# A change to a kernel

A Trainium2 kernel in raw Bass. Each change is traced through the code before it is run; then its result is given, and at the end why.

## The inputs

The reference program's inputs, by name, type and shape:

~~~text
x: float32 [32, 128, 128]
ctx_1024: float32 [32, 128, 128]
L0_xattn_Wq: float32 [128, 128]
L0_xattn_bq: float32 [128]
L0_xattn_Wk: float32 [128, 128]
L0_xattn_bk: float32 [128]
L0_xattn_Wv: float32 [128, 128]
L0_xattn_bv: float32 [128]
L0_xattn_Wo: float32 [128, 128]
L0_xattn_bo: float32 [128]
L0_ffn_Win: float32 [128, 64]
L0_ffn_bin_: float32 [64]
L0_ffn_W1: float32 [64, 16]
L0_ffn_b1: float32 [64, 16]
L0_ffn_W2: float32 [64, 16]
L0_ffn_b2: float32 [64]
L0_ffn_Wout: float32 [64, 128]
L0_ffn_bout: float32 [128]
L1_xattn_ln_gamma: float32 [128]
L1_xattn_ln_beta: float32 [128]
L1_xattn_w_q: float32 [128, 1024]
L1_xattn_w_kv: float32 [128, 2048]
L1_xattn_w_out: float32 [1024, 128]
L1_xattn_b_out: float32 [128]
L1_xattn_gate: float32 [1]
L1_ffn_Wg: float32 [128, 8]
L1_ffn_bg: float32 [8]
L1_ffn_W1: float32 [8, 128, 512]
L1_ffn_b1: float32 [8, 512]
L1_ffn_W2: float32 [8, 512, 128]
L1_ffn_b2: float32 [8, 128]
~~~

## The kernel

This version passes the check below. Parts that the changes do not touch are left out, as marked.

~~~python
from contextlib import ExitStack
import concourse.bass as bass
from concourse import mybir
F32 = mybir.dt.float32
F32R = mybir.dt.float32r
F16 = mybir.dt.float16
I32 = mybir.dt.int32
U32 = mybir.dt.uint32
ALU = mybir.AluOpType
ACT = mybir.ActivationFunctionType
AX_X = mybir.AxisListType.X
P = 128
B = 32
J = 4
G = B // J
N = J * P
TOPK = 32
BLANK = -3.0e38
M, INNER = 64, 16
HT = M * INNER // P
HEADS, DH = 16, 64
QUADS = HEADS // 4 * J
E, HID = 8, 512
HC = HID // P
LN_EPS = 1e-5
GATE_EPS = 1e-12
LEAD = 1
A_PH, B_PH, C_PH = range(3)
C_NORM, D_NORM = 2 * G, 3 * G
class Own:
    def __init__(self, eng, sem, gone_by):
        self.eng, self.sem, self.gone_by = eng, sem, gone_by
        self.base, self.n, self.i, self.per, self.first = 0, 0, 0, 0, 0
    def loop(self, i, first, per):
        self.base += self.n
        self.i, self.first, self.per, self.n = i, first, per, 0
    def end_loop(self, rounds):
        assert self.n == self.per, f"{self.n} marks in a round, {self.per} said"
        self.base += rounds * self.per
        self.i, self.per, self.first, self.n = 0, 0, 0, 0
    def did(self, ins):
        ins.then_inc(self.sem, 1)
        self.n += 1
    def after(self):
        self.eng.wait_ge(self.sem, self.i * self.per + (self.base - self.first * self.per + self.n))
    def after_apart(self):
        self.after()
        self.eng.sem_inc(self.gone_by, 1)
def build(nc, t, out):
    with ExitStack() as ctx:
        def sb(name, shape, dt=F32):
            return ctx.enter_context(nc.sbuf_tensor(name, shape, dt))
        def sem(name):
            return ctx.enter_context(nc.semaphore(name))
        x_all = sb("x_all", [P, G, N])
# ... lines 56 to 60 left out
        x32 = sb("x32", [P, N])
# ... lines 62 to 67 left out
        hid = sb("hid", [P, 8, N])
# ... lines 69 to 110 left out
        c32 = sb("c32", [P, N])
# ... lines 112 to 123 left out
        hhi, hlo = h16[:, 0, :, :], h16[:, 1, :, :]
        wg = sb("wg", [P, E])
# ... lines 126 to 129 left out
        lg = sb("lg", [P, J, E])
        lmax = sb("lmax", [P, J])
        ge = sb("ge", [P, J, E])
        gs = sb("gs", [P, J])
        gr = sb("gr", [P, J])
        g8 = sb("g8", [P, J, 8])
        gi = sb("gi", [P, J, 8], U32)
        gif = sb("gif", [P, J, 8])
        gm = sb("gm", [P, 2, J, E])
        gw = sb("gw", [P, J, E])
        gT = ctx_raw[0:E, :]
        acc = c32
        zb = vp[:, :, :].rearrange("p j n -> p (j n)").rearrange("p (k n) -> p k n", n=N)
        w1_raw = sb("w1_raw", [P, HID])
        w2_raw = sb("w2_raw", [P, HC, P])
        vflat = vp[:, :, :].rearrange("p j n -> p (j n)")
        wq_raw = vflat[:, 0:1024]
        wkv_raw = vflat[:, 1024:3072]
        wo_raw = vflat[:, 3072:4096].rearrange("p (a n) -> p a n", n=P)
        qflat = qp[:, :, :].rearrange("p h n -> p (h n)")
# ... lines 150 to 153 left out
        ps = ctx.enter_context(nc.psum_tensor("ps", [P, 8, N], F32))
# ... lines 155 to 159 left out
        ctx_kept = sem("ctx_kept")
# ... lines 161 to 164 left out
        pool_own = sem("pool_own")
        pool_own2 = sem("pool_own2")
# ... lines 167 to 172 left out
        xn_ok = sem("xn_ok")
        xn_turned = sem("xn_turned")
        x32_ok = sem("x32_ok")
        xsplit_ok = sem("xsplit_ok")
        ctx_turned = sem("ctx_turned")
        ctxA_ok = sem("ctxA_ok")
        x_done = [sem(f"x_done{p}") for p in range(3)]
        a_q, a_k, a_v, a_s, a_t, a_o = map(sem, ("a_q", "a_k", "a_v", "a_s", "a_t", "a_o"))
        a_qe, a_ke, a_ve, a_se, a_te = map(sem, ("a_qe", "a_ke", "a_ve", "a_se", "a_te"))
        a_first = sem("a_first")
        a_exp = sem("a_exp")
        a_p = sem("a_p")
        b_z, b_r, b_o = map(sem, ("b_z", "b_r", "b_o"))
        c_fed, c_qe, c_ve, c_s, c_max = map(sem, ("c_fed", "c_qe", "c_ve", "c_s", "c_max"))
        c_exp, c_norm, c_t, c_te, c_pv = map(sem, ("c_exp", "c_norm", "c_t", "c_te", "c_pv"))
        c_csplit, c_c32 = sem("c_csplit"), sem("c_c32")
        d_lg, d_lgs, d_ex, d_gate, d_gt, d_gte, d_b2, d_init = map(
            sem, ("d_lg", "d_lgs", "d_ex", "d_gate", "d_gt", "d_gte", "d_b2", "d_init"))
        d_h = sem("d_h")
        d_l1, d_g, d_l2, d_comb, d_store = map(sem, ("d_l1", "d_g", "d_l2", "d_comb", "d_store"))
        SIGNALS = {
            "pe": (xn_turned, ctx_turned, a_q, a_k, a_v, a_s, a_t, a_o, b_z, b_o, c_fed, c_s, c_t, c_pv,
                   d_lg, d_gt, d_b2, d_l1, d_l2),
            "act": (x32_ok, ctxA_ok, a_qe, a_ke, a_ve, a_se, a_te, a_exp, b_r, c_qe, c_exp, c_te, d_ex, d_g),
            "dve": (xn_ok, xsplit_ok, a_first, a_p, c_ve, c_max, c_norm, c_csplit, d_lgs, d_gate, d_gte,
                    d_init, d_comb, d_h, *x_done),
            "pool": (c_c32, e_split, ctx_kept, xb_ok),
        }
        def start(eng, who):
            for s in SIGNALS[who]:
                eng.sem_inc(s, LEAD)
        NW0, NROWS, NLW = 4, 23, 3
        def grp(a, i):
            return a[:, bass.ds(i, 1), :].rearrange("p a n -> p (a n)")
        def blk(a, j):
            return a[:, P * j:P * (j + 1)]
        def bank(b):
            return ps[:, b, :]
        def groups(eng, step):
            with eng.Fori(0, G - 1) as i:
                step(i, False)
            step(G - 1, True)
        FEEDS = []
# ... lines 216 to 219 left out
        NF = len(FEEDS)
        def q_before(f):
            return sum(kind == "q" for kind, _, _ in FEEDS[:f])
        SETUP_BANKS = (0, 1, 6)
        def four_heads(w, s):
            return w[:, :].rearrange("p (g a o n) -> p g a o n", g=2, a=4, o=2)[:, s % 4 // 2, :, s % 2, :]
        TURN = 7
# ... lines 227 to 232 left out
            def load(i):
                sp.dma_start(grp(x_all, i).rearrange("p (j d) -> p j d", j=J),
                             x_v[:, bass.ds(i, 1), :, :].rearrange("t a j d -> t (a j) d")).then_inc(ld_x, 16)
                if not isinstance(i, int):
                    sp.wait_ge(ctx_turned, LEAD + i)
                    sp.sem_inc(gone_by, 1)
                sp.dma_start(ctx_raw[:, :].rearrange("p (j d) -> p j d", j=J),
                             c_v[:, bass.ds(i, 1), :, :].rearrange("t a j d -> t (a j) d")).then_inc(ld_ctx, 16)
            def load_expert(e):
                sp.wait_ge(e_split, LEAD + e)
                sp.sem_inc(gone_by, 1)
                sp.dma_start(w1_raw[:, :].unsqueeze(1),
                             t["L1_ffn_W1"].rearrange("e p h -> p e h")[:, bass.ds(e, 1), :]).then_inc(ld_e, 16)
                sp.dma_start(w2_raw[:, :, :],
                             t["L1_ffn_W2"].rearrange("e (c p) n -> p e c n", p=P)[:, bass.ds(e, 1), :, :]
                             .rearrange("p a c n -> p (a c) n")).then_inc(ld_e, 16)
                sp.wait_ge(ld_e, 32 * e + 32)
                sp.sem_inc(gone_by, 1)
# ... lines 251 to 253 left out
            def row(a):
                return a.rearrange("(a n) -> a n", a=1)
# ... lines 256 to 306 left out
        def _(pool):
            start(pool, "pool")
            pool.memset(ident[:, :], 0.0).then_inc(pool_own, 1)
            pool.iota(iota_i[:, :], pattern=[[1, E]], base=0, channel_multiplier=0).then_inc(pool_own, 1)
            pool.wait_ge(pool_own, 2)
            pool.affine_select(out=ident[:, :], in_=ident[:, :], compare_op=ALU.not_equal, fill=1.0, base=0,
                               pattern=[[-1, P]], channel_multiplier=1).then_inc(ident_ok, 1)
            pool.tensor_copy(iota[:, :], iota_i[:, :]).then_inc(ident_ok, 1)
            def add_bias(i, count, bias):
                pool.wait_ge(xn_ok, LEAD + count)
                x = grp(x_all, i).rearrange("p (j d) -> p j d", j=J)
                pool.tensor_tensor(x, x, bias[:, :].unsqueeze(1).to_broadcast([P, J, P]), ALU.add).then_inc(xb_ok, 1)
            def keep_ctx(i):
                pool.wait_ge(ctxA_ok, LEAD + i + 1)
                pool.tensor_copy(grp(ctxT_all, i), ctxA).then_inc(ctx_kept, 1)
            def split_expert(e):
                pool.wait_ge(ld_e, 32 * e + 32)
                w = w1hi[:, :].rearrange("p (e h) -> p e h", e=E)[:, bass.ds(e, 1), :]
                l = w1lo[:, :].rearrange("p (e h) -> p e h", e=E)[:, bass.ds(e, 1), :]
                w2 = w2hi[:, :, :].rearrange("p (e c) n -> p e (c n)", e=E)[:, bass.ds(e, 1), :]
                l2 = w2lo[:, :, :].rearrange("p (e c) n -> p e (c n)", e=E)[:, bass.ds(e, 1), :]
                raw, raw2 = w1_raw[:, :].unsqueeze(1), w2_raw[:, :, :].rearrange("p c n -> p (c n)").unsqueeze(1)
                pool.tensor_copy(w, raw).then_inc(pool_own, 1)
                pool.tensor_copy(w2, raw2).then_inc(pool_own, 1)
                pool.wait_ge(pool_own, 2 * e + 4)
                pool.tensor_tensor(l, raw, w.bitcast(F32), ALU.subtract).then_inc(pool_own2, 1)
                pool.tensor_tensor(l2, raw2, w2, ALU.subtract).then_inc(e_split, 1)
            def a_step(g):
                keep_ctx(g + 1)
                add_bias(g + 1, 2 * g + 2, boA)
                if isinstance(g, int):
                    pool.wait_ge(set_dve, 12)
                add_bias(g, 2 * g + 3, boB)
            keep_ctx(0)
            add_bias(0, 1, boA)
            a_step(0)
            with pool.Fori(0, G - 2) as i:
                a_step(i + 1)
                split_expert(i)
            add_bias(G - 1, 2 * G, boB)
            split_expert(G - 2)
            split_expert(G - 1)
            pool.wait_ge(ctx_kept, LEAD + G)
            for j in range(J):
                pool.tensor_copy(blk(c32, j), ctxT_all[:, 0, P * j:P * (j + 1)]).then_inc(c_c32, 1)
            with pool.Fori(0, G - 1) as i:
                add_bias(i, C_NORM + 1 + i, boC)
                for j in range(J):
                    pool.wait_ge(c_s, LEAD + QUADS * i + 4 * j + 4)
                    pool.tensor_copy(blk(c32, j), blk(grp(ctxT_all, i + 1), j)).then_inc(c_c32, 1)
            add_bias(G - 1, C_NORM + G, boC)
        @block.tensor
        def _(pe):
            start(pe, "pe")
            def turn(dst, src, n=P, mark=None):
                ins = pe.transpose(dst, src, ident[0:n, 0:n])
                if mark is not None:
                    ins.then_inc(mark, 1)
            def split_mm(dst, wh, wl, ah, al, mark=None):
                pe.matmul(dst, wh, ah, start=True, stop=False)
                pe.matmul(dst, wh, al, start=False, stop=False)
                ins = pe.matmul(dst, wl, ah, start=False, stop=True)
                if mark is not None:
                    ins.then_inc(mark, 1)
            def turn_x(n, *free):
                pe.wait_ge(xn_ok, LEAD + n + 1)
                pe.wait_ge(x32_ok, LEAD + n)
                for s, v in free:
                    pe.wait_ge(s, LEAD + v)
                for j in range(J):
                    turn(blk(bank(TURN), j), blk(xn, j), mark=xn_turned if j == J - 1 else None)
            def turn_ctx(i, x_count):
                pe.wait_ge(ld_ctx, 16 * i + 16)
                pe.wait_ge(x32_ok, LEAD + x_count)
                for j in range(J):
                    turn(blk(bank(TURN), j), blk(ctx_raw, j), mark=ctx_turned if j == J - 1 else None)
# ... lines 383 to 414 left out
            def a_back(g):
                pe.wait_ge(a_p, LEAD + J * g + J)
                pe.wait_ge(x_done[A_PH], LEAD + J * g)
                for j in range(J):
                    turn(blk(bank(6), j), blk(eA, j), mark=a_t if j == J - 1 else None)
                pe.wait_ge(a_te, LEAD + g + 1)
                pe.wait_ge(a_ve, LEAD + g + 1)
                for j in range(J):
                    ins = pe.matmul(blk(bank(6), j), blk(ptA, j), blk(vA, j), start=True, stop=True)
                ins.then_inc(a_o, 1)
            def b_hidden(i):
                pe.wait_ge(xsplit_ok, LEAD + i + 1)
                for k in range(HT):
                    pe.wait_ge(b_r, LEAD + HT * i + max(k - 1, 0))
                    w = slice(P * k, P * (k + 1))
                    split_mm(bank(k % 2), wzhi[:, w], wzlo[:, w], xhi[:, :], xlo[:, :], mark=b_z)
            def b_out(i, js):
                if js[0] == 0:
                    pe.wait_ge(b_r, LEAD + HT * i + HT)
                    pe.wait_ge(x_done[B_PH], LEAD + i)
                for j in js:
                    for k in range(HT):
                        ins = pe.matmul(blk(bank(2), j), blk(zb[:, k, :], j), w2o[:, k, :],
                                        start=(k == 0), stop=(k == HT - 1))
                if js[-1] == J - 1:
                    ins.then_inc(b_o, 1)
            def ahead(g, more):
                if more:
                    turn_x(2 * g + 1)
                    turn_ctx(g + 1, 2 * g + 2)
                    a_front(g + 1, 2 * g + 2)
                    turn_x(2 * g + 2, (ctxA_ok, g + 2))
                else:
                    turn_x(2 * g + 1)
            def ab_step(i, more=True):
                b_hidden(i)
                b_out(i, (0, 1))
                a_back(i + 1)
                b_out(i, (2, 3))
                ahead(i + 1, more)
# ... lines 455 to 488 left out
            def c_step(i, first=False, last=False, tail=False):
                def feed_bank(f):
                    if f < 2:
                        pe.wait_ge(c_ve, LEAD + QUADS * i)
                        pe.wait_ge(c_qe, LEAD + 16 * i)
                    else:
                        kind, s, a = FEEDS[f - 2]
                        if kind == "q":
                            pe.wait_ge(c_qe, LEAD + 16 * i + q_before(f - 2) + 1)
                        else:
                            pe.wait_ge(c_ve, LEAD + QUADS * i + s + 1)
                    return bank(4 + f % 2)
                def feed_q(f):
                    b = feed_bank(f)
                    _, s, a = FEEDS[f]
                    c = slice(0, N // 2) if s < 8 else slice(N // 2, N)
                    for k in range(2):
                        h = 4 * (s % 4) + 2 * a + k
                        w = slice(P * h, P * (h + 1))
                        split_mm(b[:, N // 2 * k:N // 2 * (k + 1)], mhi[:, w], mlo[:, w], xhi[:, c], xlo[:, c],
                                 mark=c_fed if k else None)
                def feed_v(f):
                    b = feed_bank(f)
                    _, s, _ = FEEDS[f]
                    j, q = s // 4, s % 4
                    if q == 0:
                        pe.wait_ge(c_csplit, LEAD + J * i + j + 1)
                    w = slice(N * q, N * (q + 1))
                    split_mm(b, blk(chi, j), blk(clo, j), vohi[:, w], volo[:, w], mark=c_fed)
                def scores(s):
                    j, q = s // 4, s % 4
                    if q == 0:
                        pe.wait_ge(c_c32, LEAD + J * i + j + 1)
                    if j % 2 == 0:
                        pe.wait_ge(c_qe, LEAD + 16 * i + 8 * (j // 2) + 2 * q + 2)
                    pe.wait_ge(c_exp, LEAD + QUADS * i + (max(s - 1, 0) if first else s - 1))
                    for a in range(4):
                        ins = pe.matmul(blk(bank(s % 2), a), blk(qp[:, 4 * q + a, :], j % 2), blk(c32, j),
                                        start=True, stop=True)
                    ins.then_inc(c_s, 1)
                def turn_p(u):
                    pe.wait_ge(c_norm, LEAD + QUADS * i + u + 1)
                    pe.wait_ge(c_te, LEAD + QUADS * i + (max(u - 1, 0) if first else u - 1))
                    for a in range(4):
                        turn(blk(bank(2 + u % 2), a), blk(pr[:, u % 4, :], a), mark=c_t if a == 3 else None)
                def attend(u):
                    j, q = u // 4, u % 4
                    pe.wait_ge(c_te, LEAD + QUADS * i + u + 1)
                    pe.wait_ge(c_ve, LEAD + QUADS * i + u + 1)
                    if q == 0:
                        pe.wait_ge(x_done[C_PH], LEAD + J * i + j)
                    for a in range(4):
                        h = 4 * q + a
                        ins = pe.matmul(bank(6)[:, 0:P], blk(pt[:, u % 2, :], a), blk(vp[:, j % 2, :], h),
                                        start=(h == 0), stop=(h == HEADS - 1))
                    ins.then_inc(c_pv, 1)
                if not tail:
                    pe.wait_ge(xsplit_ok, LEAD + G + i + 1)
                for s in range(QUADS, QUADS + 4) if tail else range(QUADS):
                    if s < QUADS:
# ... lines 549 to 558 left out
            pe.wait_ge(x_done[B_PH], LEAD + G)
            c_step(0, first=True)
            with pe.Fori(1, G - 1) as i:
                c_step(i)
            c_step(G - 1, last=True)
            c_step(G - 1, tail=True)
            def d_step(i, last):
                def layer1(e):
                    for c in range(HC):
                        if e == 0:
                            pe.wait_ge(d_g, LEAD + E * HC * i)
                        else:
                            pe.wait_ge(d_g, LEAD + E * HC * i + HC * (e - 1) + c + 1)
                        w = slice(HID * e + P * c, HID * e + P * (c + 1))
                        split_mm(bank(c), w1hi[:, w], w1lo[:, w], xhi[:, :], xlo[:, :], mark=d_l1)
                def layer2(e):
                    pe.wait_ge(d_h, LEAD + E * i + e + 1)
                    pe.wait_ge(d_comb, LEAD + E * i + max(e - 1, 0))
                    for j in range(J):
                        for c in range(HC):
                            k, w = HC * (e % 2) + c, HC * e + c
                            dst = blk(bank(4 + e % 2), j)
                            pe.matmul(dst, blk(hhi[:, k, :], j), w2hi[:, w, :], start=(c == 0), stop=False)
                            pe.matmul(dst, blk(hhi[:, k, :], j), w2lo[:, w, :], start=False, stop=False)
                            ins = pe.matmul(dst, blk(hlo[:, k, :], j), w2hi[:, w, :], start=False, stop=(c == HC - 1))
                    ins.then_inc(d_l2, 1)
                pe.wait_ge(x32_ok, LEAD + D_NORM + i + 1)
                pe.wait_ge(d_init, LEAD + i)
                for j in range(J):
                    ins = pe.matmul(bank(6)[:, E * j:E * (j + 1)], blk(x32, j), wg[:, :], start=True, stop=True)
                ins.then_inc(d_lg, 1)
                pe.wait_ge(xsplit_ok, LEAD + 2 * G + i + 1)
                for s in range(E + 2):
                    if s < E:
                        layer1(s)
                    if s == 2:
                        pe.wait_ge(d_gate, LEAD + i + 1)
                        for j in range(J):
                            ins = pe.transpose(bank(6)[0:E, P * j:P * (j + 1)], gw[:, j, :], ident[:, :])
                        ins.then_inc(d_gt, 1)
                    if s == 6 and not last:
                        turn_x(D_NORM + 1 + i)
                    if s >= 2:
                        layer2(s - 2)
                    if s == 2:
                        pe.wait_ge(d_gte, LEAD + i + 1)
                        for j in range(J):
                            ins = pe.matmul(blk(bank(6), j), gT[:, P * j:P * (j + 1)], b2e[:, :], start=True, stop=True)
                        ins.then_inc(d_b2, 1)
            pe.wait_ge(x_done[C_PH], LEAD + B)
            pe.wait_ge(c_te, LEAD + QUADS * G)
            groups(pe, d_step)
        @block.scalar
        def _(act):
            start(act, "act")
            def empty_turn(n, aff, *freed):
                act.wait_ge(xn_turned, LEAD + n + 1)
                for s, v in freed:
                    act.wait_ge(s, LEAD + v)
                if aff:
                    act.activation(x32[:, :], bank(TURN), ACT.Identity, scale=cols[:, VC + 2:VC + 3],
                                   bias=cols[:, VC + 3:VC + 4]).then_inc(x32_ok, 1)
                else:
                    act.activation(x32[:, :], bank(TURN), ACT.Copy).then_inc(x32_ok, 1)
            def empty_ctx(g):
                act.wait_ge(ctx_turned, LEAD + g + 1)
                act.wait_ge(a_v, LEAD + g)
                act.wait_ge(a_k, LEAD + g)
                act.wait_ge(ctx_kept, LEAD + g)
                act.activation(ctxA, bank(TURN), ACT.Copy).then_inc(ctxA_ok, 1)
            act.wait_ge(set_pe, 1)
            act.activation(w0T[:, :, :].rearrange("p a n -> p (a n)"), bank(0)[:, 0:3 * P], ACT.Copy).then_inc(set_act, 1)
            act.wait_ge(set_pe, 2)
            act.activation(cols[:, 0:B1C + 32], bank(1)[:, 0:B1C + 32], ACT.Copy).then_inc(set_act, 1)
            act.wait_ge(ld_rows, 16 * NROWS)
            act.activation(tgate[:, :], gate[:, :], ACT.Tanh).then_inc(act_own, 1)
            act.wait_ge(set_pe, 3)
            act.activation(wvo[:, :], blk(bank(2), 0), ACT.Copy).then_inc(set_act, 1)
            def a_front(g):
                act.wait_ge(a_q, LEAD + g + 1)
                act.wait_ge(a_s, LEAD + g)
                act.activation(qA, bank(3), ACT.Identity, bias=cols[:, VC:VC + 1]).then_inc(a_qe, 1)
                act.wait_ge(a_k, LEAD + g + 1)
                act.activation(kA, bank(3), ACT.Identity, bias=cols[:, VC + 1:VC + 2]).then_inc(a_ke, 1)
                act.wait_ge(a_s, LEAD + g + 1)
                act.wait_ge(a_exp, LEAD + g)
                act.activation(sA, bank(5), ACT.Copy, scale=P ** -0.5).then_inc(a_se, 1)
                act.wait_ge(a_v, LEAD + g + 1)
                act.wait_ge(a_o, LEAD + g)
                act.activation(vA, bank(4), ACT.Copy).then_inc(a_ve, 1)
            def a_exps(g):
                act.wait_ge(a_first, LEAD + g + 1)
                act.wait_ge(a_se, LEAD + g + 1)
                act.wait_ge(a_t, LEAD + g)
                for j in range(J):
                    ins = act.activation(blk(eA, j), blk(sA, j), ACT.Exp, bias=negA[:, j:j + 1])
                ins.then_inc(a_exp, 1)
            def a_turned(g):
                act.wait_ge(a_t, LEAD + g + 1)
                act.wait_ge(a_o, LEAD + g)
                act.activation(ptA, bank(6), ACT.Copy).then_inc(a_te, 1)
            def b_hidden(i, ks):
                act.wait_ge(b_o, LEAD + i)
                for k in ks:
                    act.wait_ge(b_z, LEAD + HT * i + k + 1)
                    act.activation(zb[:, k, :], bank(k % 2), ACT.Relu, bias=cols[:, CC + k:CC + k + 1]).then_inc(b_r, 1)
            def ahead(g, more, *freed):
                if more:
                    empty_turn(2 * g + 1, False, (xsplit_ok, g))
                    empty_ctx(g + 1)
                    a_front(g + 1)
                    empty_turn(2 * g + 2, False, (a_q, g + 2), *freed)
                else:
                    empty_turn(2 * g + 1, False, (xsplit_ok, g), *freed)
            def ab_step(i, more=True):
                b_hidden(i, range(0, 4))
                a_exps(i + 1)
                b_hidden(i, range(4, HT))
                a_turned(i + 1)
                ahead(i + 1, more, (b_z, HT * i + HT))
# ... lines 679 to 686 left out
            for s in range(8):
# ... lines 688 to 691 left out
                else:
                    act.activation(four_heads(vohi, s), src, ACT.Copy, scale=tgate[:, 0:1]).then_inc(act_own, 1)
            a_exps(0)
            a_turned(0)
# ... lines 696 to 700 left out
            empty_turn(C_NORM, True, (b_z, HT * G), (xsplit_ok, G))
            def c_step(i, first=False, last=False, tail=False):
                for s in range(QUADS, QUADS + 3) if tail else range(QUADS):
                    for f, (kind, fs, a) in enumerate(FEEDS):
                        if fs == s and kind == "q":
                            h = 4 * (s % 4) + 2 * a
                            act.wait_ge(c_fed, LEAD + NF * i + f + 1)
                            act.activation(qp[:, h:h + 2, :].rearrange("p h n -> p (h n)"), bank(4 + f % 2),
                                           ACT.Copy).then_inc(c_qe, 1)
                    u = s - 1
                    if u < QUADS and (u >= 0 or not first):
                        act.wait_ge(c_max, LEAD + QUADS * i + u + 1)
                        if u >= 4 or not first:
                            act.wait_ge(c_t, LEAD + QUADS * i + u - 3)
                        for a in range(4):
                            ins = act.activation(blk(pr[:, u % 4, :], a), blk(bank(u % 2), a), ACT.Exp, scale=-1.0,
                                                 bias=nmax[:, u % 4, a:a + 1], accum_out=psums[:, u % 4, a:a + 1])
                        ins.then_inc(c_exp, 1)
                    u = s - 3
                    if u < QUADS and (u >= 0 or not first):
                        act.wait_ge(c_t, LEAD + QUADS * i + u + 1)
                        if u >= 2 or not first:
                            act.wait_ge(c_pv, LEAD + QUADS * i + u - 1)
                        act.activation(pt[:, u % 2, :], bank(2 + u % 2), ACT.Copy).then_inc(c_te, 1)
                    if s == 12:
                        empty_turn(C_NORM + 1 + i, not last, (c_fed, NF * i + 27))
            c_step(0, first=True)
            with act.Fori(1, G - 1) as i:
                c_step(i)
            c_step(G - 1, last=True)
            c_step(G - 1, tail=True)
            def d_step(i, last):
                act.wait_ge(d_lgs, LEAD + i + 1)
                act.activation(ge[:, :, :], lg[:, :, :], ACT.Exp).then_inc(d_ex, 1)
                for e in range(E):
                    act.wait_ge(d_h, LEAD + E * i + max(e - 1, 0))
                    for c in range(HC):
                        act.wait_ge(d_l1, LEAD + E * HC * i + HC * e + c + 1)
                        act.activation(hid[:, HC * (e % 2) + c, :], bank(c), ACT.Gelu,
                                       bias=cols[:, B1C + HC * e + c:B1C + HC * e + c + 1]).then_inc(d_g, 1)
                if not last:
                    empty_turn(D_NORM + 1 + i, False, (d_l1, E * HC * i + E * HC))
            groups(act, d_step)
        @block.vector
        def _(dve):
            start(dve, "dve")
            own = Own(dve, dve_own, gone_by)
            def moments(src):
                dve.sem_inc(gone_by, 1)
                for j in range(J):
                    own.did(dve.bn_stats(stats[:, j, :], blk(src, j)))
                own.after_apart()
                for j in range(J):
                    own.did(dve.bn_aggr(mv[:, j, :], stats[:, j, :]))
                own.after()
                own.did(dve.tensor_scalar(var[:, :], mv[:, :, 1], LN_EPS, None, ALU.add))
            def rstd():
                own.after()
                own.did(dve.tensor_scalar(nwt[:, 0, :].bitcast(I32), var[:, :].bitcast(I32), 1, None,
                                          ALU.arith_shift_right))
                own.after()
                own.did(dve.tensor_scalar(nwt[:, 1, :].bitcast(I32), nwt[:, 0, :].bitcast(I32), -1.0,
                                          float(0x5F3759DF), ALU.mult, ALU.add))
                for y, z in ((1, 4), (4, 1), (1, 0)):
                    own.after()
                    own.did(dve.tensor_tensor(nwt[:, 2, :], nwt[:, y, :], nwt[:, y, :], ALU.mult))
                    own.after()
                    own.did(dve.scalar_tensor_tensor(nwt[:, 3, :], nwt[:, 2, :], -0.5, var[:, :], ALU.mult, ALU.mult))
                    own.after()
                    own.did(dve.scalar_tensor_tensor(nwt[:, z, :], nwt[:, 3, :], 1.5, nwt[:, y, :], ALU.add, ALU.mult))
            def scale(src, n=None):
                if n is not None:
                    dve.wait_ge(xn_turned, LEAD + n)
                own.after()
                for j in range(J):
                    ins = dve.tensor_scalar(blk(xn1 if n is None else xn, j), blk(src, j), mv[:, j, 0:1],
                                            nwt[:, 0, j:j + 1], ALU.subtract, ALU.mult)
                    if n is not None and j == J - 1:
                        ins.then_inc(xn_ok, 1)
                    else:
                        own.did(ins)
            MOMENTS, RSTD, SCALE = 2 * J + 1, 11, J - 1
            NORM = MOMENTS + RSTD + SCALE
            def norm(src, n):
                moments(src)
                rstd()
                scale(src, n)
            def split_x(n):
                dve.wait_ge(x32_ok, LEAD + n + 1)
                own.did(dve.tensor_copy(xhi[:, :], x32[:, :]))
                own.after()
                dve.tensor_tensor(xlo[:, :], x32[:, :], xhi[:, :].bitcast(F32), ALU.subtract).then_inc(xsplit_ok, 1)
# ... lines 793 to 854 left out
            CHOOSE = 8 * J + 1
            def a_update(g, xb_count):
                dve.wait_ge(a_o, LEAD + g + 1)
                dve.wait_ge(xb_ok, LEAD + xb_count)
                own.after()
                for j in range(J):
                    xj = blk(grp(x_all, g), j)
                    dve.scalar_tensor_tensor(xj, blk(bank(6), j), rA[:, j:j + 1], xj, ALU.mult,
                                             ALU.add).then_inc(x_done[A_PH], 1)
            def b_update(i, xb_count):
                dve.wait_ge(b_o, LEAD + i + 1)
                dve.wait_ge(xb_ok, LEAD + xb_count)
                x = grp(x_all, i)
                dve.tensor_tensor(x, x, bank(2), ALU.add).then_inc(x_done[B_PH], 1)
            def ab_step(i, more=True):
                g = i + 1
                choose(g)
                if more:
                    dve.wait_ge(ld_x, 16 * (i + 2) + 16)
                    norm(grp(x_all, i + 2), 2 * g + 1)
                a_update(g, 2 * i + 2)
                b_update(i, 2 * i + 3)
                dve.wait_ge(x_done[A_PH], LEAD + J * g + J)
                norm(grp(x_all, g), 2 * g + 2 if more else 2 * g + 1)
                split_x(2 * g + 2 if more else 2 * g + 1)
# ... lines 880 to 891 left out
            def split_ctx(src, j):
                own.did(dve.tensor_copy(blk(chi, j), src))
                own.after()
                dve.tensor_tensor(blk(clo, j), src, blk(chi, j).bitcast(F32), ALU.subtract).then_inc(c_csplit, 1)
# ... lines 896 to 906 left out
            def c_step(i, first=False, last=False, tail=False):
                nxt = None if tail else x_all[:, 0, :] if last else grp(x_all, i + 1)
                for s in range(QUADS, QUADS + 5) if tail else range(QUADS):
                    if s % 4 == 0 and (s >= 8 or not first):
                        j = s // 4 - 2
                        dve.wait_ge(c_pv, LEAD + QUADS * i + 4 * j + 4)
                        if j == 0:
                            dve.wait_ge(xb_ok, LEAD + C_NORM + 1 + i)
                        xj = blk(grp(x_all, i if j >= 0 else i - 1), j % J)
                        dve.tensor_tensor(xj, xj, bank(6)[:, 0:P], ALU.add).then_inc(x_done[C_PH], 1)
                    if s < QUADS:
                        f = FEEDS.index(("v", s, 0))
                        dve.wait_ge(c_fed, LEAD + NF * i + f + 1)
                        dve.tensor_copy(vp[:, s // 4 % 2, N * (s % 4):N * (s % 4 + 1)], bank(4 + f % 2)).then_inc(c_ve, 1)
                        dve.wait_ge(c_s, LEAD + QUADS * i + s + 1)
                        dve.tensor_reduce(nmax[:, s % 4, :], bank(s % 2).rearrange("p (a n) -> p a n", n=P),
                                          AX_X, ALU.min).then_inc(c_max, 1)
                    u = s - 2
                    if u < QUADS and (u >= 0 or not first):
                        dve.wait_ge(c_exp, LEAD + QUADS * i + u + 1)
                        own.did(dve.reciprocal(prec[:, u % 4, :], psums[:, u % 4, :]))
                        own.after()
                        pv = pr[:, u % 4, :].rearrange("p (a n) -> p a n", n=P)
                        dve.tensor_tensor(pv, pv, prec[:, u % 4, :].unsqueeze(2).to_broadcast([P, 4, P]),
                                          ALU.mult).then_inc(c_norm, 1)
                    if s == 2 and not last:
                        moments(nxt)
                    if s == 3 and not last:
                        rstd()
                    if s == 4 and not last:
                        scale(nxt)
                    if s == 6:
                        own.after()
                        if last:
                            dve.wait_ge(x_done[C_PH], LEAD + J)
                        moments(nxt if last else xn1)
                    if s == 7:
                        rstd()
                    if s == 8:
                        scale(nxt if last else xn1, C_NORM + 1 + i)
                    if s == 13:
                        split_x(C_NORM + 1 + i)
                    if s % 4 == 1:
                        j = s // 4 - 1
                        if j < 0:
                            if not first and not tail:
                                split_ctx(blk(grp(ctxT_all, i), J - 1), J - 1)
                        elif not last and not tail:
                            split_ctx(blk(grp(ctxT_all, i + 1), j), j)
# ... lines 956 to 958 left out
                c_step(i)
            own.end_loop(G - 2)
            c_step(G - 1, last=True)
            c_step(G - 1, tail=True)
            def split_h(i, e):
                k = slice(HC * (e % 2), HC * (e % 2 + 1))
                dve.wait_ge(d_g, LEAD + E * HC * i + HC * (e + 1))
                dve.wait_ge(d_l2, LEAD + E * i + max(e - 1, 0))
                own.did(dve.tensor_copy(hhi[:, k, :], hid[:, k, :]))
                own.after()
                dve.tensor_tensor(hlo[:, k, :], hid[:, k, :], hhi[:, k, :], ALU.subtract).then_inc(d_h, 1)
            def acc_init(i):
                dve.wait_ge(d_gt, LEAD + i + 1)
                dve.wait_ge(d_b2, LEAD + i)
                dve.tensor_copy(gT[:, :], bank(6)[0:E, :]).then_inc(d_gte, 1)
                dve.wait_ge(d_b2, LEAD + i + 1)
                dve.wait_ge(d_store, 16 * LEAD + 16 * i)
                dve.tensor_tensor(acc[:, :], grp(x_all, i), bank(6), ALU.add).then_inc(d_init, 1)
                dve.wait_ge(d_init, LEAD + i + 1)
            def d_step(i, last):
                bcast = lambda a: a.unsqueeze(2).to_broadcast([P, J, E])
                dve.wait_ge(d_lg, LEAD + i + 1)
                own.did(dve.tensor_tensor(lg[:, :, :], bank(6)[:, 0:J * E].rearrange("p (j e) -> p j e", e=E),
                                          bg[:, :].unsqueeze(1).to_broadcast([P, J, E]), ALU.add))
                own.after()
                own.did(dve.tensor_reduce(lmax[:, :], lg[:, :, :], AX_X, ALU.max))
                own.after()
                dve.tensor_tensor(lg[:, :, :], lg[:, :, :], bcast(lmax[:, :]), ALU.subtract).then_inc(d_lgs, 1)
                dve.wait_ge(d_ex, LEAD + i + 1)
                own.did(dve.tensor_reduce(gs[:, :], ge[:, :, :], AX_X, ALU.add))
                own.after()
                own.did(dve.reciprocal(gr[:, :], gs[:, :]))
                own.after()
                own.did(dve.tensor_tensor(lg[:, :, :], ge[:, :, :], bcast(gr[:, :]), ALU.mult))
                own.after_apart()
# ... lines 994 to 1009 left out
                own.did(dve.tensor_reduce(gs[:, :], ge[:, :, :], AX_X, ALU.add))
                own.after()
                own.did(dve.tensor_scalar(gs[:, :], gs[:, :], GATE_EPS, None, ALU.max))
                own.after()
                own.did(dve.reciprocal(gr[:, :], gs[:, :]))
                own.after()
                dve.wait_ge(d_gt, LEAD + i)
                dve.tensor_tensor(gw[:, :, :], ge[:, :, :], bcast(gr[:, :]), ALU.mult).then_inc(d_gate, 1)
                for s in range(1, E + 3):
                    if s <= E:
                        split_h(i, s - 1)
                    if s == 2:
                        acc_init(i)
                    if s == E and not last:
                        split_x(D_NORM + 1 + i)
                    if s >= 3:
                        e = s - 3
                        dve.wait_ge(d_l2, LEAD + E * i + e + 1)
                        for j in range(J):
                            ins = dve.scalar_tensor_tensor(blk(acc, j), blk(bank(4 + e % 2), j), gw[:, j, e:e + 1],
                                                           blk(acc, j), ALU.mult, ALU.add)
                        ins.then_inc(d_comb, 1)
                        dve.wait_ge(d_comb, LEAD + E * i + e + 1)
                    if s == 3 and not last:
                        moments(grp(x_all, i + 1))
                    if s == 4 and not last:
                        rstd()
                    if s == 5 and not last:
                        scale(grp(x_all, i + 1), D_NORM + 1 + i)
            dve.wait_ge(x_done[C_PH], LEAD + B)
            GATES = 2 + 3 + 2 * J + 1 + 2 + 1 + 1 + 1 + 1 + 1
            with dve.Fori(0, G - 1) as i:
                own.loop(i, 0, E + GATES + NORM + 1)
                d_step(i, False)
            own.end_loop(G - 1)
            d_step(G - 1, True)
_INS = ['x', 'ctx_1024', 'L0_xattn_Wq', 'L0_xattn_bq', 'L0_xattn_Wk', 'L0_xattn_bk', 'L0_xattn_Wv', 'L0_xattn_bv',
        'L0_xattn_Wo', 'L0_xattn_bo', 'L0_ffn_Win', 'L0_ffn_bin_', 'L0_ffn_W1', 'L0_ffn_b1', 'L0_ffn_W2',
        'L0_ffn_b2', 'L0_ffn_Wout', 'L0_ffn_bout', 'L1_xattn_ln_gamma', 'L1_xattn_ln_beta', 'L1_xattn_w_q',
        'L1_xattn_w_kv', 'L1_xattn_w_out', 'L1_xattn_b_out', 'L1_xattn_gate', 'L1_ffn_Wg', 'L1_ffn_bg',
        'L1_ffn_W1', 'L1_ffn_b1', 'L1_ffn_W2', 'L1_ffn_b2']
def kernel(**inputs):
# ... lines 1052 to 1056 left out
    for name in _INS:
        a = np.ascontiguousarray(inputs[name])
        arrays[f"in_{name}"] = a
        t[name] = nc.dram_tensor(f"in_{name}", a.shape, mybir.dt.from_np(a.dtype), kind="ExternalInput").ap()
    out = nc.dram_tensor("out_0", (B, P, P), F32, kind="ExternalOutput").ap()
# ... lines 1062 to 1065 left out
~~~

## The check

Each version is built for the chip and then run in the instruction-level simulator with its race detector on. The run must end, and the outputs must be finite and agree with the reference within bounds. A version can fail by a data race, a semaphore race, a deadlock, NaN or inf, wrong values, a read of memory that it has not written, or a refusal by the build. The simulator fills memory that was never written with NaN and refuses most reads of bytes that still belong to an earlier tile.

## Change 1, to the kernel above

~~~diff
--- before.py
+++ after.py
@@ -26,6 +26,7 @@
 GATE_EPS = 1e-12
 LEAD = 1
 A_PH, B_PH, C_PH = range(3)
+W2SCALE = 256
 C_NORM, D_NORM = 2 * G, 3 * G
 class Own:
     def __init__(self, eng, sem, gone_by):
@@ -136,11 +137,12 @@
         gi = sb("gi", [P, J, 8], U32)
         gif = sb("gif", [P, J, 8])
         gm = sb("gm", [P, 2, J, E])
+        gnext = sb("gnext", [P, J, E])
         gw = sb("gw", [P, J, E])
         gT = ctx_raw[0:E, :]
         acc = c32
         zb = vp[:, :, :].rearrange("p j n -> p (j n)").rearrange("p (k n) -> p k n", n=N)
-        w1_raw = sb("w1_raw", [P, HID])
+        w1_raw = c32
         w2_raw = sb("w2_raw", [P, HC, P])
         vflat = vp[:, :, :].rearrange("p j n -> p (j n)")
         wq_raw = vflat[:, 0:1024]
@@ -188,13 +190,15 @@
         c_csplit, c_c32 = sem("c_csplit"), sem("c_c32")
         d_lg, d_lgs, d_ex, d_gate, d_gt, d_gte, d_b2, d_init = map(
             sem, ("d_lg", "d_lgs", "d_ex", "d_gate", "d_gt", "d_gte", "d_b2", "d_init"))
+        d_hi = sem("d_hi")
         d_h = sem("d_h")
         d_l1, d_g, d_l2, d_comb, d_store = map(sem, ("d_l1", "d_g", "d_l2", "d_comb", "d_store"))
         SIGNALS = {
             "pe": (xn_turned, ctx_turned, a_q, a_k, a_v, a_s, a_t, a_o, b_z, b_o, c_fed, c_s, c_t, c_pv,
                    d_lg, d_gt, d_b2, d_l1, d_l2),
-            "act": (x32_ok, ctxA_ok, a_qe, a_ke, a_ve, a_se, a_te, a_exp, b_r, c_qe, c_exp, c_te, d_ex, d_g),
-            "dve": (xn_ok, xsplit_ok, a_first, a_p, c_ve, c_max, c_norm, c_csplit, d_lgs, d_gate, d_gte,
+            "act": (x32_ok, ctxA_ok, a_qe, a_ke, a_ve, a_se, a_te, a_exp, b_r, c_qe, c_exp, c_te, d_ex, d_g, d_gte,
+                    d_hi),
+            "dve": (xn_ok, xsplit_ok, a_first, a_p, c_ve, c_max, c_norm, c_csplit, d_lgs, d_gate,
                     d_init, d_comb, d_h, *x_done),
             "pool": (c_c32, e_split, ctx_kept, xb_ok),
         }
@@ -327,9 +331,11 @@
                 l2 = w2lo[:, :, :].rearrange("p (e c) n -> p e (c n)", e=E)[:, bass.ds(e, 1), :]
                 raw, raw2 = w1_raw[:, :].unsqueeze(1), w2_raw[:, :, :].rearrange("p c n -> p (c n)").unsqueeze(1)
                 pool.tensor_copy(w, raw).then_inc(pool_own, 1)
+                pool.tensor_scalar(raw2, raw2, float(W2SCALE), None, ALU.mult).then_inc(pool_own, 1)
+                pool.wait_ge(pool_own, 3 * e + 4)
                 pool.tensor_copy(w2, raw2).then_inc(pool_own, 1)
-                pool.wait_ge(pool_own, 2 * e + 4)
                 pool.tensor_tensor(l, raw, w.bitcast(F32), ALU.subtract).then_inc(pool_own2, 1)
+                pool.wait_ge(pool_own, 3 * e + 5)
                 pool.tensor_tensor(l2, raw2, w2, ALU.subtract).then_inc(e_split, 1)
             def a_step(g):
                 keep_ctx(g + 1)
@@ -562,6 +568,11 @@
                 c_step(i)
             c_step(G - 1, last=True)
             c_step(G - 1, tail=True)
+            def logits(n):
+                pe.wait_ge(x32_ok, LEAD + D_NORM + n + 1)
+                for j in range(J):
+                    ins = pe.matmul(bank(6)[:, E * j:E * (j + 1)], blk(x32, j), wg[:, :], start=True, stop=True)
+                ins.then_inc(d_lg, 1)
             def d_step(i, last):
                 def layer1(e):
                     for c in range(HC):
@@ -582,21 +593,16 @@
                             pe.matmul(dst, blk(hhi[:, k, :], j), w2lo[:, w, :], start=False, stop=False)
                             ins = pe.matmul(dst, blk(hlo[:, k, :], j), w2hi[:, w, :], start=False, stop=(c == HC - 1))
                     ins.then_inc(d_l2, 1)
-                pe.wait_ge(x32_ok, LEAD + D_NORM + i + 1)
-                pe.wait_ge(d_init, LEAD + i)
-                for j in range(J):
-                    ins = pe.matmul(bank(6)[:, E * j:E * (j + 1)], blk(x32, j), wg[:, :], start=True, stop=True)
-                ins.then_inc(d_lg, 1)
                 pe.wait_ge(xsplit_ok, LEAD + 2 * G + i + 1)
                 for s in range(E + 2):
                     if s < E:
                         layer1(s)
-                    if s == 2:
+                    if s == 1:
                         pe.wait_ge(d_gate, LEAD + i + 1)
                         for j in range(J):
                             ins = pe.transpose(bank(6)[0:E, P * j:P * (j + 1)], gw[:, j, :], ident[:, :])
                         ins.then_inc(d_gt, 1)
-                    if s == 6 and not last:
+                    if s == 4 and not last:
                         turn_x(D_NORM + 1 + i)
                     if s >= 2:
                         layer2(s - 2)
@@ -605,8 +611,12 @@
                         for j in range(J):
                             ins = pe.matmul(blk(bank(6), j), gT[:, P * j:P * (j + 1)], b2e[:, :], start=True, stop=True)
                         ins.then_inc(d_b2, 1)
+                    if s == 5 and not last:
+                        pe.wait_ge(d_init, LEAD + i + 1)
+                        logits(i + 1)
             pe.wait_ge(x_done[C_PH], LEAD + B)
             pe.wait_ge(c_te, LEAD + QUADS * G)
+            logits(0)
             groups(pe, d_step)
         @block.scalar
         def _(act):
@@ -729,17 +739,29 @@
                 c_step(i)
             c_step(G - 1, last=True)
             c_step(G - 1, tail=True)
+            def gate_exp(n):
+                act.wait_ge(d_lgs, LEAD + n + 1)
+                act.activation(ge[:, :, :], lg[:, :, :], ACT.Exp).then_inc(d_ex, 1)
             def d_step(i, last):
-                act.wait_ge(d_lgs, LEAD + i + 1)
-                act.activation(ge[:, :, :], lg[:, :, :], ACT.Exp).then_inc(d_ex, 1)
                 for e in range(E):
                     act.wait_ge(d_h, LEAD + E * i + max(e - 1, 0))
                     for c in range(HC):
                         act.wait_ge(d_l1, LEAD + E * HC * i + HC * e + c + 1)
                         act.activation(hid[:, HC * (e % 2) + c, :], bank(c), ACT.Gelu,
                                        bias=cols[:, B1C + HC * e + c:B1C + HC * e + c + 1]).then_inc(d_g, 1)
-                if not last:
-                    empty_turn(D_NORM + 1 + i, False, (d_l1, E * HC * i + E * HC))
+                    k = slice(HC * (e % 2), HC * (e % 2 + 1))
+                    act.wait_ge(d_g, LEAD + E * HC * i + HC * (e + 1))
+                    act.wait_ge(d_l2, LEAD + E * i + max(e - 1, 0))
+                    act.activation(hhi[:, k, :], hid[:, k, :], ACT.Copy).then_inc(d_hi, 1)
+                    if e == 1:
+                        act.wait_ge(d_gt, LEAD + i + 1)
+                        act.wait_ge(d_b2, LEAD + i)
+                        act.activation(gT[:, :], bank(6)[0:E, :], ACT.Copy, scale=float(W2SCALE)).then_inc(d_gte, 1)
+                    if e == 4 and not last:
+                        empty_turn(D_NORM + 1 + i, False, (d_lg, i + 1))
+                    if e == 6 and not last:
+                        gate_exp(i + 1)
+            gate_exp(0)
             groups(act, d_step)
         @block.vector
         def _(dve):
@@ -962,29 +984,26 @@
             c_step(G - 1, tail=True)
             def split_h(i, e):
                 k = slice(HC * (e % 2), HC * (e % 2 + 1))
-                dve.wait_ge(d_g, LEAD + E * HC * i + HC * (e + 1))
+                dve.wait_ge(d_hi, LEAD + E * i + e + 1)
                 dve.wait_ge(d_l2, LEAD + E * i + max(e - 1, 0))
-                own.did(dve.tensor_copy(hhi[:, k, :], hid[:, k, :]))
-                own.after()
                 dve.tensor_tensor(hlo[:, k, :], hid[:, k, :], hhi[:, k, :], ALU.subtract).then_inc(d_h, 1)
             def acc_init(i):
-                dve.wait_ge(d_gt, LEAD + i + 1)
-                dve.wait_ge(d_b2, LEAD + i)
-                dve.tensor_copy(gT[:, :], bank(6)[0:E, :]).then_inc(d_gte, 1)
                 dve.wait_ge(d_b2, LEAD + i + 1)
                 dve.wait_ge(d_store, 16 * LEAD + 16 * i)
                 dve.tensor_tensor(acc[:, :], grp(x_all, i), bank(6), ALU.add).then_inc(d_init, 1)
                 dve.wait_ge(d_init, LEAD + i + 1)
-            def d_step(i, last):
-                bcast = lambda a: a.unsqueeze(2).to_broadcast([P, J, E])
-                dve.wait_ge(d_lg, LEAD + i + 1)
+            def bcast(a):
+                return a.unsqueeze(2).to_broadcast([P, J, E])
+            def gate_logits(n):
+                dve.wait_ge(d_lg, LEAD + n + 1)
                 own.did(dve.tensor_tensor(lg[:, :, :], bank(6)[:, 0:J * E].rearrange("p (j e) -> p j e", e=E),
                                           bg[:, :].unsqueeze(1).to_broadcast([P, J, E]), ALU.add))
                 own.after()
                 own.did(dve.tensor_reduce(lmax[:, :], lg[:, :, :], AX_X, ALU.max))
                 own.after()
                 dve.tensor_tensor(lg[:, :, :], lg[:, :, :], bcast(lmax[:, :]), ALU.subtract).then_inc(d_lgs, 1)
-                dve.wait_ge(d_ex, LEAD + i + 1)
+            def gates(n):
+                dve.wait_ge(d_ex, LEAD + n + 1)
                 own.did(dve.tensor_reduce(gs[:, :], ge[:, :, :], AX_X, ALU.add))
                 own.after()
                 own.did(dve.reciprocal(gr[:, :], gs[:, :]))
@@ -1013,15 +1032,22 @@
                 own.after()
                 own.did(dve.reciprocal(gr[:, :], gs[:, :]))
                 own.after()
-                dve.wait_ge(d_gt, LEAD + i)
-                dve.tensor_tensor(gw[:, :, :], ge[:, :, :], bcast(gr[:, :]), ALU.mult).then_inc(d_gate, 1)
+                own.did(dve.tensor_tensor(gnext[:, :, :], ge[:, :, :], bcast(gr[:, :]), ALU.mult))
+            def use_gates(*free):
+                own.after()
+                for s, v in free:
+                    dve.wait_ge(s, LEAD + v)
+                dve.tensor_scalar(gw[:, :, :], gnext[:, :, :], 1.0 / W2SCALE, None, ALU.mult).then_inc(d_gate, 1)
+            def d_step(i, last):
+                dve.wait_ge(d_gate, LEAD + i + 1)
                 for s in range(1, E + 3):
+                    if s == E and not last:
+                        dve.wait_ge(d_l1, LEAD + E * HC * i + E * HC)
+                        split_x(D_NORM + 1 + i)
                     if s <= E:
                         split_h(i, s - 1)
-                    if s == 2:
+                    if s == 3:
                         acc_init(i)
-                    if s == E and not last:
-                        split_x(D_NORM + 1 + i)
                     if s >= 3:
                         e = s - 3
                         dve.wait_ge(d_l2, LEAD + E * i + e + 1)
@@ -1030,16 +1056,25 @@
                                                            blk(acc, j), ALU.mult, ALU.add)
                         ins.then_inc(d_comb, 1)
                         dve.wait_ge(d_comb, LEAD + E * i + e + 1)
-                    if s == 3 and not last:
-                        moments(grp(x_all, i + 1))
-                    if s == 4 and not last:
-                        rstd()
-                    if s == 5 and not last:
-                        scale(grp(x_all, i + 1), D_NORM + 1 + i)
+                    if not last:
+                        if s == 1:
+                            moments(grp(x_all, i + 1))
+                        elif s == 2:
+                            rstd()
+                            scale(grp(x_all, i + 1), D_NORM + 1 + i)
+                        elif s == 6:
+                            gate_logits(i + 1)
+                        elif s == 7:
+                            gates(i + 1)
+                if not last:
+                    use_gates((d_gt, i + 1))
             dve.wait_ge(x_done[C_PH], LEAD + B)
-            GATES = 2 + 3 + 2 * J + 1 + 2 + 1 + 1 + 1 + 1 + 1
+            gate_logits(0)
+            gates(0)
+            use_gates()
+            GATES = 2 + 3 + 2 * J + 1 + 2 + 1 + 1 + 1 + 1 + 1 + 1
             with dve.Fori(0, G - 1) as i:
-                own.loop(i, 0, E + GATES + NORM + 1)
+                own.loop(i, 0, GATES + NORM + 1)
                 d_step(i, False)
             own.end_loop(G - 1)
             d_step(G - 1, True)
~~~

### Trace

1. Hunks in diff order.
   - `W2SCALE = 256` is added.
   - `gnext` is new, [P, J, E] fp32. `w1_raw` becomes `c32`, both [P, 512] fp32.
   - Semaphore `d_hi` is new. `d_gte` and `d_hi` are started by ACT, and `d_gte` leaves DVE's list.
   - `split_expert` gains an in-place scale of `w2_raw`, and the `pool_own` counts change.
   - PE: `logits(n)` moves to a prologue and s == 5. The `gw` transposes move to s == 1 and `turn_x` to s == 4 (banks 6 and 7).
   - ACT: writes `hhi` and `gT`, with `empty_turn` at e == 4 and `gate_exp` at e == 6.
   - DVE: `split_h` is halved, `acc_init` moves to s == 3, gating is split into `gate_logits`, `gates` and `use_gates`, and the mark count changes.

2. Does the expert DMA into `c32` meet another user? `load_expert(0)` waits `e_split >= LEAD`, which Pool's `start` gives, so the DMA can land early. The printed C-phase writers of `c32` are Pool's copies, issued after `split_expert(G - 1)`. With E = G = 8, that call is expert 7 and waits `ld_e >= 256`, so every load has landed. Pool's last read of `raw` precedes the `c32` copies on the same queue, and each Q7 core keeps its own 16 partitions in instruction order, as the Trainium skill's GPSIMD page describes. PE reads `c32` only after `c_c32`. `acc` writes come in D, after PE. Whether an A-phase or setup view shares `c32` lies in omitted lines, which remain a residue of doubt.

3. Pool counts. Memset and iota give 2. For e = 0, copy w makes 3 and the scale makes 4; `wait_ge(pool_own, 4)` needs both, so copy w2 reads scaled data. It makes 5, and `wait_ge(pool_own, 5)` precedes l2. For e = 3 the base is 11 and the waits are 13 and 14; for e = 7 the base is 23 and the waits are 25 and 26. All increments come from Pool in this order. The next DMA into `w2_raw` waits `e_split`, incremented by l2. The counts agree.

4. Are values preserved? w2 and its residue carry 256, `gw` carries 1/256, and the combine multiplies them. `gT` is scaled by 256, so `b2e` gets the true gate. Weights times 256 stay small against fp16's range for ordinary weight sizes. The result is algebraically unchanged.

5. Bank 6 in step i = 0. `logits(0)` follows `x_done[C_PH] >= LEAD + B`, so attend's output has been read. `gate_logits(0)` reads it. `d_gate` = LEAD+1 follows on DVE, and PE waits it before the transposes. ACT waits `d_gt >= LEAD+1` and copies `gT`. PE waits `d_gte >= LEAD+1` before the b2 matmul. `acc_init` waits `d_b2 >= LEAD+1` and gives `d_init`. PE at s == 5 waits `d_init` before `logits(1)`. Step 1 repeats it with `d_gate` = LEAD+2 from `use_gates` after DVE's read. No two engines touch bank 6 together. `gT`'s old reader is covered by `d_b2 >= LEAD + i`.

6. `x32`: may ACT overwrite it at e == 4 of step i while an old reader remains? Readers are `logits(i)`, covered by `(d_lg, i + 1)`, and `split_x(D_NORM + i)`. ACT has by then waited `d_l1` of step i, and PE issued those matmuls only after `xsplit_ok >= LEAD + 2 * G + i + 1`. The missing direct wait is supplied transitively. For i = 0 the split is `split_x(C_NORM + 1 + i)` with i = G-1, number 3G, so it holds. Bank 7 and `xn` use `x32_ok` and `xn_turned` with matching n.

7. `xhi`/`xlo`: the next split at s == 8 waits `d_l1 >= LEAD + 32i + 32`, so layer1(7) has finished. Good.

8. `hhi` and `hid`. ACT at e = 2 waits `d_h >= LEAD+8i+1` before overwriting `hid` slot 0, so DVE's subtraction for e = 0 is over. Before `hhi` it waits `d_g` for its own gelus and `d_l2 >= LEAD+8i+1`, so layer2(0) has read. DVE subtracts after `d_hi >= LEAD+8i+e+1`. At e = 0 of the next step, `d_h` and `d_l2` at LEAD+8(i+1) cover both slots. An ACT fp16 write to SBUF is legal.

9. Does the pipeline stop? PE s = 2: layer2(0) needs split_h(0); `d_gte` needs ACT e = 1, whose gelus need only layer1(1). PE s = 4: `turn_x` needs `xn_ok` from DVE s = 2. ACT e = 4 needs `d_l2` +3, layer2(2) in PE s = 4, which needs split_h(2) and combine 0 at DVE s = 3. That needs b2 from PE s = 2. PE s = 5: layer2(3) needs DVE s = 4, and `logits(i+1)` needs `x32_ok` from ACT e = 4, which needs the earlier `d_lg`.

10. Later in the trip. DVE s = 6 runs split_h(5), needing ACT e = 5, whose `d_l2` +4 comes before logits in PE s = 5. Then `gate_logits` has `d_lg`. ACT e = 6 stores `hhi` first, then waits `d_lgs`. DVE s = 7 needs `d_hi` +7, already given, then `d_ex`. DVE s = 8 needs layer1(7), which needs ACT e = 6's gelus only. PE s = 9: layer2(7) needs split_h(7) and combine 5, both at DVE s = 8. No cycle. The last step skips turn, logits, exp, split and gates on all engines consistently.

11. Gating buffers. `use_gates` waits `d_gt >= LEAD + i + 1` and `own.after()`, so PE's `gw` reads and the `gnext` write are done; DVE's combines of step i precede, each waited by `d_comb`. `ge` is rewritten after `d_lgs` of n, which follows DVE's earlier reads; `lg` is rewritten after `d_ex` of n-1. Total `d_gate`: 1 + 7 = 8 = G. Part of `gates` is omitted, but the diff leaves that part untouched.

12. Marks per round: the old sum had 8 for split_h; those go, and gnext adds one to `GATES`, matching `GATES + NORM + 1` (NORM 9+11+3, split_x 1). Prologue marks enter `base` at `own.loop`. The assert holds. `bcast`'s move changes nothing, and `gnext` is written before `use_gates` reads it. SBUF shrinks: 128 bytes added, 2048 removed per partition.

13. Weighing: no fault follows from the printed lines. The riskiest new access is the expert DMA into `c32`, closed by `pool.wait_ge(ld_e, 32 * e + 32)` and Pool order ahead of the C copies, subject to unseen aliases. Next is ACT's earlier `x32` write, closed through `d_l1` and `xsplit_ok`. The forecast is a pass.

Verdict before the run: it passes the check (chance of passing: 82 in 100).

### Result

The version failed with a data race.

~~~text
RaceCondition: Single-core race (core 0)
WRITE(c32) without proper synchronization with prior op READ(c32) which is Pool instruction #72, but this WRITE is only synchronized with Pool instructions through #71.
Prior Instruction I-273 :  PL TensorTensor out=[dt.float32r@w1lo_set+3584:[[4096, 128], [1, 512]]] in=[dt.float32@c32_set:[[512, 128], [1, 512]], dt.float32@w1hi_set+3584:[[4096, 128], [1, 512]]] op=AluOpType.subtract  update:S[pool_own2]++1
Current Instruction I-277 :  PL TensorCopy wait:S[ctx_kept]>=9 out=[dt.float32@c32_set:[[512, 128], [1, 128]]] in=[dt.float32@ctxT_all_set:[[4096, 128], [1, 128]]]  update:S[c_c32]++1
~~~

## Why change 1 failed

Another version passed the same check. Against the failing version:

~~~diff
--- before.py
+++ after.py
@@ -353,6 +353,7 @@
             split_expert(G - 2)
             split_expert(G - 1)
             pool.wait_ge(ctx_kept, LEAD + G)
+            pool.wait_ge(pool_own2, E)
             for j in range(J):
                 pool.tensor_copy(blk(c32, j), ctxT_all[:, 0, P * j:P * (j + 1)]).then_inc(c_c32, 1)
             with pool.Fori(0, G - 1) as i:
~~~

The cause is `w1_raw = c32`. In `split_expert`, `pool.tensor_tensor(l, raw, w.bitcast(F32), ALU.subtract).then_inc(pool_own2, 1)` now reads `c32`. I-273 writes at offset 3584 = 7 × 512, so it is expert 7's. After `split_expert(G - 1)` comes only `pool.wait_ge(ctx_kept, LEAD + G)`, 1 + 8 = 9, and then I-277 overwrites `c32`. The `ctx_kept` increments are the `LEAD` from `start` and one from each of eight `keep_ctx` copies, all issued before I-273, so reaching 9 says nothing about it.

The "#71" is likely expert 7's copy of `w2`: `pool.wait_ge(pool_own, 3 * e + 5)` gives 26 = 2 + 3 × 8, which covers that copy, issued just before the subtraction #72.

The message supplies the deciding rule: a Pool write needs a wait or an explicit drain covering an earlier Pool read of the same bytes; queue order is not enough.

The repair's `pool.wait_ge(pool_own2, E)` requires all eight subtractions (six in the loop, two after), so the missing edge is supplied.

On a chip (not run) only the checker objects. Both accesses start at partition 0 and span 128, and by the Trainium skill's GPSIMD page each core starts the next instruction after finishing its share of the last. So the same core reads, then writes.

The trace in hindsight. Step 2 went wrong. It found exactly this pair, then closed it with "Pool's last read of `raw` precedes the `c32` copies on the same queue". It assumed that issue order with matching cores satisfies the race detector. The check includes that detector, and the same page asks for a semaphore wait where cores differ. The kernel's own style was a sign: `pool.wait_ge(pool_own, 3 * e + 5)` stands between two Pool instructions that depend on each other.

Asking which wait covers the `pool_own2` increment would have shown none: no printed line waits on that semaphore, and `ctx_kept` is raised by other, earlier copies. In the passing kernel `w1_raw` was its own tensor, so those copies wrote other bytes.

Step 13 repeats the error when it names "Pool order" as the closing line. The rest of step 2, that all loads have landed at `ld_e` 256, holds. The counts in steps 3 and 12 hold on recount.

To carry over. When a buffer is aliased onto another that the same Pool queue writes later, find the wait or explicit drain that covers the last read. Queue order and matching partitions may save the chip, but they do not satisfy this race detector.
